# A change to a kernel

A Trainium2 kernel in raw Bass. Each change is traced through the code before it is run; then its result is given, and at the end why.

## The inputs

From the reference program:

~~~python
kernel_name = 'mk_adaln_d1_jaxref_r4_1a3681'
~~~

The reference program's inputs, by name, type and shape:

~~~text
L0_attn_x: float32 [1, 4096, 256]
L0_attn_Wq: float32 [16, 16, 16]
L0_attn_Wp: float32 [256, 256]
L0_attn_bp: float32 [256]
L0_ffn_ln_gamma: float32 [256]
L0_ffn_ln_beta: float32 [256]
L0_ffn_fc1_q: int32 [256, 1024]
L0_ffn_fc1_scales: float32 [2, 1024]
L0_ffn_fc1_bias: float32 [1024]
L0_ffn_fc2_q: int32 [1024, 256]
L0_ffn_fc2_scales: float32 [8, 256]
L0_ffn_fc2_bias: float32 [256]
L0_c: float32 [1, 256]
L0_wmod: float32 [256, 1536]
~~~

## The kernel

This version passes the check below. Parts that the changes do not touch are left out, as marked.

~~~python
from contextlib import ExitStack
import concourse.bass as bass
from concourse import mybir
F32, F16, BF16, I32 = mybir.dt.float32, mybir.dt.float16, mybir.dt.bfloat16, mybir.dt.int32
ALU = mybir.AluOpType
ACT = mybir.ActivationFunctionType
AX = mybir.AxisListType
P = 128
BANK = 512
N, D = 4096, 256
H, E = 16, 16
F = 1024
EPS = 1e-5
TILES = N // P
HALF = N // 2
DC = D // P
FT = F // P
GT = BANK // P
G = N // BANK
E1 = E + 1
KEEP = E - 2
KAPPA_BITS = 13
KAPPA = float(1 << KAPPA_BITS)
REACH = 120.0
Q_HEADS = 4
Q_GROUPS = H // Q_HEADS
GROUPS = G * Q_GROUPS
STEPS = TILES // 2
PAIRS = STEPS * Q_HEADS
S_RING, P_RING, K_RING = 3, 12, 4
K_STEPS = STEPS // 4
K_PAIRS = K_STEPS * Q_HEADS
FILL_K, FILL_Q, FILL_SHIFT = 16 * 8, 16 * 8, 16 * 2
RSQRT_STEPS = 12
ROUNDS = -(-GROUPS * PAIRS // S_RING)
FIRST = [-(-gg * PAIRS // S_RING) for gg in range(GROUPS + 1)]
TURN_ATT, PROJECT, TURN_Z2, UP, DOWN, PIECES = 0, 2, 6, 8, 24, 40
PARTS = [(0, 2), (2, 4)]
def places(gg):
    length = FIRST[gg + 1] - FIRST[gg]
    ahead = S_RING * FIRST[gg] - gg * PAIRS
    rounds = [1] + list(range(4 if ahead == 2 else 3, length, 2))
    return rounds if length == 22 else rounds[:-1]
def units(gg):
    spans, done = [], 0
    for r in range(FIRST[gg + 1] - FIRST[gg]):
        more = 0 if r < 2 else 1 if r in places(gg) else 2
        spans.append((done, done + more))
        done += more
    return spans
# ... lines 51 to 66 left out
PIECE_IN, TANH_IN, HIDDEN_IN = plan()
# ... lines 68 to 70 left out
class Scope:
    def __init__(self, ctx, nc, stage):
        self.nc, self.stage, self.stack = nc, stage, ctx.enter_context(ExitStack())
    def take(self, name, words):
        return self.stack.enter_context(self.nc.sbuf_tensor(f"{self.stage}_{name}", [P, words], F32))[:, :]
    def banks(self, name, n):
        return self.stack.enter_context(self.nc.psum_tensor(f"{self.stage}_{name}", [P, n, BANK], F32))[:, :, :]
    def close(self):
        self.stack.close()
def wait(eng, semaphore, value):
    if value > 0:
        eng.wait_ge(semaphore, value)
def keep_running(pe, bank, operand, times):
    for _ in range(times):
        pe.matmul(bank, operand, operand, start=True, stop=True)
def rsqrt_guess(dve, y, v, work, step, n):
    shifted, v_eps = work[:, 0, :], work[:, 2, :]
    k = n * RSQRT_STEPS
    dve.tensor_scalar(v_eps, v, EPS, None, ALU.add).then_inc(step, 1)
    dve.wait_ge(step, k + 1)
    dve.tensor_scalar(shifted.bitcast(I32), v_eps.bitcast(I32), 1, None, ALU.logical_shift_right).then_inc(step, 1)
# ... lines 92 to 94 left out
    square, v_eps = work[:, 1, :], work[:, 2, :]
# ... lines 96 to 103 left out
def rsqrt(dve, y, v, work, step, n):
    rsqrt_guess(dve, y, v, work, step, n)
    rsqrt_steps(dve, y, work, step, n, range(3))
    dve.wait_ge(step, (n + 1) * RSQRT_STEPS)
def adaln_layer(nc, x, wq_t, wp_t, bp, gamma, beta, fc1_q, fc1_s, fc1_b, fc2_q, fc2_s, fc2_b,
                c_in, wmod, eye, out):
    ctx = ExitStack()
    def sb(name, shape, dt=F32):
        return ctx.enter_context(nc.sbuf_tensor(name, shape, dt))
    def sem(name):
        return ctx.enter_context(nc.semaphore(name))
    with ctx:
        parts_dram = nc.dram_tensor("parts_dram", [2, D, N], F16, kind="Internal").ap()
        shift_dram = nc.dram_tensor("shift_dram", [2, H, N], F16, kind="Internal").ap()
        ident = sb("ident", [P, P])
# ... lines 119 to 122 left out
        w2 = sb("w2", [P, FT, D])
        wp = sb("wp", [P, DC, D])
        mod = sb("mod", [P, 4, D])
# ... lines 126 to 131 left out
        hidden = sb("hidden", [P, FT, BANK])
        z1 = sb("z1", [P, GT, D])
# ... lines 134 to 140 left out
        base = sb("base", [P, GT, D])[:, :, :]
# ... lines 142 to 234 left out
        FILL_MAX = 16 * 6
# ... lines 236 to 248 left out
        with nc.Block() as block:
            @block.sync
            def _(sp):
                sp.dma_start(silu_c[:, 0, :], c_in).then_inc(c_loaded, 16)
                for g in range(2):
                    sp.dma_start(x_in[:, GT * g:GT * g + GT, :], x_v[:, GT * g:GT * g + GT, :]).then_inc(x_loaded[g], 16)
                sp.dma_start(wq_rows, wq_t.rearrange("(k r) d e -> (r d) k e", k=DC)).then_inc(wq_in, 16)
                for g in range(2, G):
                    sp.dma_start(x_in[:, GT * g:GT * g + GT, :], x_v[:, GT * g:GT * g + GT, :]).then_inc(x_loaded[g], 16)
                sp.wait_ge(kappa_set, 1)
                for b in range(2):
                    for slot in range(K_RING):
                        sp.dma_start(keys[64 * b + 62:64 * b + 64, slot, :, :],
                                     kappa[0:2, :].rearrange("p (h n) -> p h n", h=Q_HEADS)).then_inc(kappa_in, 16)
                def stored(g):
                    sp.wait_ge(parts_stored[g % 2], (g // 2 + 1) * 16 * DC)
                for g in range(G):
                    sp.wait_ge(part_lo, g + 1)
                    for k in range(DC):
                        sp.dma_start(parts_dram[:, k * P:(k + 1) * P, g * BANK:(g + 1) * BANK].rearrange("s p n -> p s n"),
                                     q_parts[:, g % 2, :, k * BANK:(k + 1) * BANK]).then_inc(parts_stored[g % 2], 16)
                    if g == 1:
                        stored(0)
                        load_asks(sp, 0, 0)
                    if g >= 2:
                        stored(g - 1)
                        if g <= 4:
                            load_keys(sp, g - 2, 0)
                        else:
                            load_keys(sp, g - 5, 1)
                load_keys(sp, 3, 0)
                sp.wait_ge(fits_ready, 1)
                with sp.If(sp.value_load(fits[0:1, 0:1], min_val=0, max_val=1) == 0):
                    stored(G - 2)
                    stored(G - 1)
                    load_fall(sp, 0, 0)
                    sp.wait_ge(max_stacks, FILL_MAX)
                    load_fall(sp, 1, 1)
                    with sp.Fori(2, H) as h:
                        sp.wait_ge(row_scores, (h - 1) * (2 * TILES) + 1)
                        load_fall(sp, h, h % 2)
                    sp.wait_ge(max_stacks, FILL_MAX * H)
                sp.wait_ge(shift_split, 1)
                first_shifts(sp, 0)
                stored(G - 1)
                load_keys(sp, 3, 1)
                stored(G - 2)
            @block.gpsimd
            def _(pool):
                pool.memset(ones, 1.0).then_inc(c_step, 1)
                pool.memset(values[:, :, :, E:E1], 1.0).then_inc(ones_set, 1)
                pool.wait_ge(ones_set, 1)
            @block.scalar
            def _(act):
                wmod_v = wmod.rearrange("(k p) m -> p k m", p=P)
                act.dma_start(ident[:, :], eye).then_inc(const_in, 16)
                act.dma_start(wmod_sb[:, :, 0:2 * D], wmod_v[:, :, 0:2 * D]).then_inc(mod_in[0], 16)
                act.wait_ge(c_loaded, 16)
                act.activation(silu_c[:, 1, :], silu_c[:, 0, :], ACT.Exp, scale=-1.0).then_inc(c_exp, 1)
                def to_features(g):
                    act.wait_ge(z_turned, g + 1)
                    wait(act, q_tok_mm, g - 1)
                    for k in range(DC):
                        last = act.activation(h_feat[:, g % 2, k, :], ps_turn[:, k, :], ACT.Identity,
                                              bias=mod_col[:, k:k + 1], scale=mod_col[:, 2 + k:3 + k])
                    last.then_inc(h_ready, 1)
                act.dma_start(wmod_sb[:, :, 2 * D:], wmod_v[:, :, 2 * D:]).then_inc(mod_in[1], 16)
                act.wait_ge(col_ready, 2)
                to_features(0)
                act.wait_ge(gains_ready, 1)
                for g in range(G):
                    act.wait_ge(q_feat_mm, g + 1)
                    wait(act, parts_stored[g % 2], (g // 2) * (16 * DC))
                    act.activation(q_parts[:, g % 2, 0, :], ps_qf.rearrange("p k n -> p (k n)"), ACT.Copy, scale=double_gain)\
                       .then_inc(part_hi, 1)
                    if g + 1 < G:
                        to_features(g + 1)
                    act.wait_ge(part_hi, g + 1)
                    wait(act, norm_mm, g)
                    act.activation(squares.rearrange("p k n -> p (k n)"), q_parts[:, g % 2, 0, :], ACT.Square).then_inc(sq_ready, 1)
                    act.wait_ge(q_tok_mm, g + 1)
                    act.activation(values[:, g * GT:(g + 1) * GT, :, 0:E],
                                   ps_qt.rearrange("p b (t h e) -> p (b t) h e", h=H, e=E), ACT.Copy).then_inc(v_copied, 1)
                act.wait_ge(scale_ready, 1)
                for b in range(2):
                    act.activation(root[:, b, :], ps_norm[:, b, :], ACT.Sqrt, scale=top_scale).then_inc(root_done, 1)
                for i in range(2):
                    act.wait_ge(mod_mm, i + 1)
                    act.activation(mod[:, 2 * i:2 * i + 2, :], ps_qf[:, i, :].rearrange("p (s d) -> p s d", s=2), ACT.Copy).then_inc(mod_copied, 1)
                act.wait_ge(shift_split, 1)
                first_shifts(act, 1)
                act.activation(silu_c[:, 2, :], silu_c[:, 0, :], ACT.Exp)
# ... lines 341 to 350 left out
                def turn(g):
                    pe.wait_ge(z_ready, g + 1)
                    wait(pe, h_ready, g)
                    for k in range(DC):
                        for t in range(GT):
                            last = pe.transpose(ps_turn[:, k, t * P:(t + 1) * P], z_tok[:, g % 2, t, k * P:(k + 1) * P], ident[:, :])
                    last.then_inc(z_turned, 1)
# ... lines 358 to 428 left out
            def _(dve):
# ... lines 430 to 560 left out
                for b in range(2):
                    dve.wait_ge(root_done, b + 1)
                    dve.scalar_tensor_tensor(out=shift[:, b, :], in0=ps_norm[:, b, :], scalar=0.5 / KAPPA, in1=root[:, b, :],
                                             op0=ALU.mult, op1=ALU.add).then_inc(shift_ready, 1)
                    dve.wait_ge(shift_ready, b + 1)
                    dve.tensor_copy(shift_parts[:, 0, b, :], shift[:, b, :]).then_inc(hi_ready, 1)
                    dve.wait_ge(hi_ready, b + 1)
                    dve.tensor_tensor(shift_parts[:, 1, b, :], shift[:, b, :], shift_parts[:, 0, b, :], ALU.subtract).then_inc(shift_split, 1)
        a.close()
        a = Scope(ctx, nc, "attend")
# ... lines 571 to 573 left out
        att, x_now, x1, hid = tok("att"), tok("x_now"), tok("x1"), tok("hid")
        att_feat = a.take("att_feat", DC * BANK).rearrange("p (k n) -> p k n", k=DC)
        ffn_in = a.take("ffn_in", DC * BANK).rearrange("p (k n) -> p k n", k=DC)
        half_in = a.take("half_in", 2 * BANK).rearrange("p (r n) -> p r n", r=2)
        half_tanh = a.take("half_tanh", 2 * BANK).rearrange("p (r n) -> p r n", r=2)
        sums_sb = a.take("sums_sb", BANK)
        inverse = a.take("inverse", GT * Q_HEADS).rearrange("p (t h) -> p t h", t=GT)
        st2 = a.take("st2", GT * 6).rearrange("p (t s) -> p t s", t=GT)
        mo2 = a.take("mo2", 2 * GT * 2).rearrange("p (r t s) -> p r t s", r=2, t=GT)
        rs2 = a.take("rs2", 2 * GT).rearrange("p (r t) -> p r t", r=2)
        rsqrt_work2 = a.take("rsqrt_work2", 3 * GT).rearrange("p (s t) -> p s t", s=3)
        (sums_cleared, scores_ready, copied, exps_done, steps_done, sums_copied, sums_turned, inverse_ready,
         group_done) = (sem(n) for n in (
             "sums_cleared", "scores_ready", "copied", "exps_done", "steps_done", "sums_copied", "sums_turned",
             "inverse_ready", "group_done"))
        (xn_in, xb_ready, att_turned, af_ready, proj_mm, x1_ready, n_stats, n_mom, n_rstd, z1_ready, scaled, hid_ready,
         base_step, z2_ready, z2_turned, fi_ready, up_mm, half_ready, tanh_done, hidden_ready, down_mm, y_ready, y_stored,
         tail_turned, tail_in, tail_up, tail_hidden, tail_down, tail_base) = (sem(n) for n in (
             "xn_in", "xb_ready", "att_turned", "af_ready", "proj_mm", "x1_ready", "n_stats", "n_mom", "n_rstd", "z1_ready",
             "scaled", "hid_ready", "base_step", "z2_ready", "z2_turned", "fi_ready", "up_mm", "half_ready", "tanh_done",
             "hidden_ready", "down_mm", "y_ready", "y_stored", "tail_turned", "tail_in", "tail_up", "tail_hidden", "tail_down", "tail_base"))
        z2 = z1
        ps_scores = a.banks("scores", 2 * S_RING)
        ps_sums, ps_out = a.banks("sums", 1)[:, 0, :], a.banks("out", 1)[:, 0, :]
        projected = [ps_scores[:, 0, 0:D], ps_scores[:, 3, 0:D], ps_out[:, 0:D], ps_out[:, D:2 * D]]
        summed = [ps_scores[:, 5, :]] + [ps_scores[:, 3, :]] * (len(PARTS) - 2) + [ps_out]
        def wide(v):
            return v.unsqueeze(1).broadcast_to([P, GT, D])
        def place(n, pairs=1):
            first = 2 * (n % P_RING)
            return probs[:, first:first + 2 * pairs, :]
        def place_free(eng, n):
            if n >= P_RING:
                eng.wait_ge(steps_done, (n - P_RING) // Q_HEADS + 1)
        def load_x(eng, o):
            eng.dma_start(x_now, x_v[:, o * GT:(o + 1) * GT, :]).then_inc(xn_in, 16)
        def store_y(eng, o, lo, hi):
            eng.dma_start(out_v[:, o * GT + lo:o * GT + hi, :], base[:, lo:hi, :]).then_inc(y_stored, 16)
        with nc.Block() as block:
            @block.sync
            def _(sp):
                for part in range(2):
                    for q in range(4):
                        sp.dma_start(shift_dram[part].rearrange("h (b q n) -> q h b n", b=2, q=4)[q],
                                     shift_parts[32 * q:32 * q + H, part, :, :]).then_inc(shift_stored, 16)
                for group in range(1, Q_GROUPS):
                    load_asks(sp, 0, group)
                sp.dma_start(w1_int, fc1_q.rearrange("(k p) f -> p k f", p=P)).then_inc(weights_in, 16)
                sp.dma_start(w2_int, fc2_q.rearrange("(k p) f -> p k f", p=P)).then_inc(weights_in, 16)
                sp.dma_start(wp[:, :, :], wp_t.rearrange("(k p) f -> p k f", p=P)).then_inc(weights_in, 16)
                sp.dma_start(w1_scale, fc1_s.partition_broadcast(P)).then_inc(weights_in, 16)
                sp.dma_start(w2_scale, fc2_s.partition_broadcast(P)).then_inc(weights_in, 16)
                sp.dma_start(bp_ga[:, :], bp.partition_broadcast(P)).then_inc(weights_in, 16)
                sp.dma_start(b2_gb[:, :], fc2_b.partition_broadcast(P)).then_inc(weights_in, 16)
                sp.dma_start(gamma_col[:, :], gamma).then_inc(weights_in, 16)
                sp.dma_start(beta_col[:, :], beta).then_inc(weights_in, 16)
                sp.dma_start(b1_col[:, :], fc1_b).then_inc(weights_in, 16)
                load_x(sp, 0)
                sp.wait_ge(shift_stored, 16 * 8)
                for part in range(4 * GROUPS):
                    sp.wait_ge(scores_ready, K_PAIRS * (part + 1))
                    if part + K_RING < 4 * GROUPS:
                        load_keys(sp, part + K_RING, 0)
                        load_keys(sp, part + K_RING, 1)
                    c, within = divmod(part, 4 * Q_GROUPS)
                    if within % 4 == 3 and c + 1 < G:
                        load_asks(sp, c + 1, within // 4)
                        load_shifts(sp, c + 1, within // 4)
                    if within == 0 and c > 1:
                        sp.wait_ge(y_ready, 2 * (c - 2) + 2)
                        store_y(sp, c - 2, 2, GT)
                    if within == 8 and c > 0:
                        sp.wait_ge(x1_ready, 2 * c)
                        load_x(sp, c)
                    if within == 14 and c > 0:
                        sp.wait_ge(y_ready, 2 * (c - 1) + 1)
                        store_y(sp, c - 1, 0, 2)
                sp.wait_ge(y_ready, 2 * (G - 2) + 2)
                store_y(sp, G - 2, 2, GT)
                for part, (lo, hi) in enumerate(PARTS):
                    sp.wait_ge(y_ready, 2 * (G - 1) + part + 1)
                    store_y(sp, G - 1, lo, hi)
                sp.wait_ge(y_stored, 16 * (2 * (G - 1) + len(PARTS)))
            @block.scalar
            def _(act):
                scale = ctx.enter_context(act.register("exp_scale"))
                act.reg_load(scale, exp_scale[0:1, 0:1].bitcast(I32))
                def tanh(o, f):
                    act.wait_ge(half_ready, FT * o + f + 1)
                    wait(act, hidden_ready, FT * o + f - 1)
                    act.activation(half_tanh[:, f % 2, :], half_in[:, f % 2, :], ACT.Tanh).then_inc(tanh_done, 1)
                for at in range(ROUNDS):
                    n = S_RING * at
                    act.wait_ge(scores_ready, n + 2)
                    place_free(act, n + 1)
                    act.activation(place(n, 2), ps_scores[:, 0:4, :], ACT.Exp, scale=scale).then_inc(exps_done, 1)
                    if at in TANH_IN:
                        tanh(*TANH_IN[at])
                    if at + 1 < ROUNDS:
                        act.wait_ge(copied, at + 1)
                        act.activation(place(n + 2), place(n + 2), ACT.Exp, scale=scale).then_inc(exps_done, 1)
                for part, (lo, hi) in enumerate(PARTS):
                    cols, width = slice(lo * P, hi * P), (hi - lo) * P
                    act.wait_ge(tail_turned, part + 1)
                    for k in range(DC):
                        act.activation(ffn_in[:, k, cols], ps_scores[:, 4, k * width:(k + 1) * width], ACT.Identity,
                                       bias=beta_col[:, k:k + 1], scale=gamma_col[:, k:k + 1]).then_inc(tail_in, 1)
                    for f in range(FT):
                        act.wait_ge(tail_up, FT * part + f + 1)
                        act.activation(hidden[:, f, cols], ps_scores[:, f % 3, 0:width], ACT.Silu, bias=b1_col[:, f:f + 1]).then_inc(tail_hidden, 1)
            @block.tensor
            def _(pe):
                pe.wait_ge(kappa_in, 16 * 8)
                pe.wait_ge(shift0_in, 16 * 4)
                def scores(n):
# ... lines 689 to 697 left out
                    if n >= S_RING:
                        pe.wait_ge(copied, n // S_RING) if i == 2 else pe.wait_ge(exps_done, exps_with(n - S_RING))
                    for b in range(2):
                        rows, col = slice(64 * b, 64 * b + 64), (j % K_STEPS) * P
# ... lines 702 to 704 left out
                def weigh(gg, unit):
                    j, b = divmod(unit, 2)
                    if unit == 0:
                        pe.wait_ge(sums_cleared, 1) if gg == 0 else pe.wait_ge(group_done, gg)
                    if b == 0:
                        pe.wait_ge(exps_done, exps_with(gg * PAIRS + Q_HEADS * j + Q_HEADS - 1))
                    for hq in range(Q_HEADS):
                        last = pe.matmul(ps_sums[32 * hq:32 * hq + E1, :], values[:, j + STEPS * b, (gg % Q_GROUPS) * Q_HEADS + hq, :],
                                         place(gg * PAIRS + Q_HEADS * j + hq)[:, b, :], start=(unit == 0), stop=(unit == 2 * STEPS - 1))
                    if b == 1:
                        last.then_inc(steps_done, 1)
                def by_columns(to, held, moved, start, stop):
                    for q in range(4):
                        last = pe.matmul(to[32 * q:32 * q + 32, :], held[:, 32 * q:32 * q + 32], moved, start=start, stop=stop)
                    return last
                def turn(bank, source):
                    for t in range(GT):
                        for q in range(4):
                            last = pe.matmul(bank[32 * q:32 * q + 32, t * P:(t + 1) * P],
                                             source(t)[:, 32 * q:32 * q + 32], ident[:, :], start=True, stop=True)
                    return last
                def turn_sums(gg):
                    pe.wait_ge(sums_copied, gg + 1)
                    turn(ps_sums, lambda t: sums_sb[:, t * P:(t + 1) * P]).then_inc(sums_turned, 1)
                def turn_att(o, k, bank):
                    turn(bank, lambda t: att[:, t, k * P:(k + 1) * P]).then_inc(att_turned, 1)
                def project(t, to, ks=range(DC)):
                    for k in ks:
                        last = by_columns(to, att_feat[:, k, t * P:(t + 1) * P], wp[:, k, :], k == 0, k == DC - 1)
                    if DC - 1 in ks:
                        last.then_inc(proj_mm, 1)
                def turn_z2(k, bank):
                    turn(bank, lambda t: z2[:, t, k * P:(k + 1) * P]).then_inc(z2_turned, 1)
                def up(f, k, bank):
                    last = by_columns(bank, w1[:, k, f * P:(f + 1) * P], ffn_in[:, k, :], k == 0, k == DC - 1)
                    if k == DC - 1:
                        last.then_inc(up_mm, 1)
                def down(t, f, to):
                    last = by_columns(to, hidden[:, f, t * P:(t + 1) * P], w2[:, f, :], f == 0, f == FT - 1)
                    if f == FT - 1:
                        last.then_inc(down_mm, 1)
                def out_piece(o, s):
                    if TURN_ATT <= s < TURN_ATT + DC:
                        k = s - TURN_ATT
                        if k == 0:
                            wait(pe, y_ready, 2 * o)
                            pe.wait_ge(group_done, Q_GROUPS * o + 2)
                        else:
                            pe.wait_ge(af_ready, 2 * o + 1)
                            pe.wait_ge(group_done, Q_GROUPS * o + 4)
                        turn_att(o, k, ps_out)
                    elif PROJECT <= s < PROJECT + GT:
                        t = s - PROJECT
                        if t == 0:
                            pe.wait_ge(w_step, 4)
                            pe.wait_ge(af_ready, 2 * o + 2)
                        elif t == 2:
                            pe.wait_ge(x1_ready, 2 * o + 1)
                        project(t, ps_out[:, (t % 2) * D:(t % 2 + 1) * D])
                    elif TURN_Z2 <= s < TURN_Z2 + DC:
                        k = s - TURN_Z2
                        pe.wait_ge(z2_ready, o + 1) if k == 0 else pe.wait_ge(fi_ready, 2 * o + 1)
                        turn_z2(k, ps_out)
                    elif UP <= s < UP + DC * FT:
                        f, k = divmod(s - UP, DC)
                        if s == UP:
                            pe.wait_ge(w_step, 8 + FT)
                            pe.wait_ge(fi_ready, 2 * o + 2)
                        elif k == 0:
                            pe.wait_ge(half_ready, FT * o + f)
                        up(f, k, ps_out)
                    elif DOWN <= s < DOWN + GT * FT // 2:
                        t, pair = divmod(s - DOWN, FT // 2)
                        if s == DOWN:
                            pe.wait_ge(half_ready, FT * o + FT)
                        if t == 0:
                            pe.wait_ge(hidden_ready, FT * o + 2 * pair + 2)
                        elif t == 2 and pair == 0:
                            pe.wait_ge(y_ready, 2 * o + 1)
                        for f in (2 * pair, 2 * pair + 1):
                            down(t, f, ps_out[:, (t % 2) * D:(t % 2 + 1) * D])
# ... lines 786 to 800 left out
                pe.wait_ge(copied, ROUNDS - 1)
                pe.wait_ge(group_done, Q_GROUPS * o + 2)
                turn_att(o, 0, ps_scores[:, 4, :])
                for unit in range(units(GROUPS - 1)[-1][1], 2 * STEPS):
                    weigh(GROUPS - 1, unit)
                pe.wait_ge(af_ready, 2 * o + 1)
                pe.wait_ge(y_ready, 2 * o)
                for t in range(3):
                    project(t, projected[t], [0])
                turn_sums(GROUPS - 1)
                pe.wait_ge(group_done, GROUPS)
                turn_att(o, 1, ps_scores[:, 5, :])
                pe.wait_ge(af_ready, 2 * o + 2)
                for t in range(3):
                    project(t, projected[t], [1])
                project(3, projected[3])
                keep_running(pe, ps_scores[:, 1, 0:P], ident[:, :], 40)
                for part, (lo, hi) in enumerate(PARTS):
                    cols, width = slice(lo * P, hi * P), (hi - lo) * P
                    pe.wait_ge(z2_ready, o + part + 1)
                    wait(pe, tail_in, DC * part)
                    for k in range(DC):
                        for t in range(lo, hi):
                            col = k * width + (t - lo) * P
                            last = by_columns(ps_scores[:, 4, col:col + P], z2[:, t, k * P:(k + 1) * P], ident[:, :], True, True)
                    last.then_inc(tail_turned, 1)
                    pe.wait_ge(tail_in, DC * (part + 1))
                    for f in range(FT):
                        wait(pe, tail_hidden, FT * part + f - 2)
                        for k in range(DC):
                            last = by_columns(ps_scores[:, f % 3, 0:width], w1[:, k, f * P:(f + 1) * P], ffn_in[:, k, cols],
                                              k == 0, k == DC - 1)
                        last.then_inc(tail_up, 1)
                    for t in range(lo, hi):
                        for f in range(FT):
                            if t == lo:
                                pe.wait_ge(tail_hidden, FT * part + f + 1)
                            last = by_columns(summed[part][:, (t - lo) * D:(t - lo + 1) * D],
                                              hidden[:, f, t * P:(t + 1) * P], w2[:, f, :], f == 0, f == FT - 1)
                    last.then_inc(tail_down, 1)
            @block.vector
            def _(dve):
                def copy_sums(gg):
                    dve.wait_ge(steps_done, STEPS * (gg + 1))
                    dve.tensor_copy(sums_sb, ps_sums).then_inc(sums_copied, 1)
                def divide(gg):
                    c, group = divmod(gg, Q_GROUPS)
                    turned = ps_sums.rearrange("p (t h e) -> p t h e", t=GT, h=Q_HEADS)
                    dve.wait_ge(sums_turned, gg + 1)
                    dve.reciprocal(inverse, turned[:, :, :, E]).then_inc(inverse_ready, 1)
                    dve.wait_ge(inverse_ready, gg + 1)
                    if c > 0 and group == 0:
                        dve.wait_ge(att_turned, 2 * c)
                    cols = slice(group * Q_HEADS * E, (group + 1) * Q_HEADS * E)
                    dve.tensor_tensor(att[:, :, cols].rearrange("p t (h e) -> p t h e", h=Q_HEADS), turned[:, :, :, 0:E],
                                      inverse.unsqueeze(3).broadcast_to([P, GT, Q_HEADS, E]), ALU.mult).then_inc(group_done, 1)
                def take_att(o, k, bank):
                    dve.wait_ge(att_turned, 2 * o + k + 1)
                    dve.tensor_copy(att_feat[:, k, :], bank).then_inc(af_ready, 1)
                def residual(o, b, bank):
                    dve.wait_ge(proj_mm, GT * o + 2 * b + 2)
                    if b == 0:
                        dve.wait_ge(xb_ready, o + 1)
                        wait(dve, base_step, 3 * o)
                    dve.tensor_tensor(x1[:, 2 * b:2 * b + 2, :], bank.rearrange("p (t d) -> p t d", d=D),
                                      x_now[:, 2 * b:2 * b + 2, :], ALU.add).then_inc(x1_ready, 1)
                def copy_scores(n):
                    dve.wait_ge(scores_ready, n + 1)
                    place_free(dve, n)
                    dve.tensor_copy(place(n), ps_scores[:, 4:6, :]).then_inc(copied, 1)
                def add_bias(o):
                    dve.wait_ge(xn_in, 16 * (o + 1))
                    dve.tensor_tensor(x_now, x_now, wide(bp_ga[:, :]), ALU.add).then_inc(xb_ready, 1)
                def base_of(o, i):
                    if i == 0:
                        wait(dve, y_stored, 32 * o)
                        if o == 0:
                            dve.wait_ge(shift_stored, 16 * 8)
                        dve.tensor_tensor(base, hid, wide(mod[:, 3, :]), ALU.mult).then_inc(base_step, 1)
                    else:
                        dve.wait_ge(base_step, 3 * o + i)
                        dve.tensor_tensor(base, base, [wide(b2_gb[:, :]), x1][i - 1], ALU.add).then_inc(base_step, 1)
                def bn_stats(src, tiles, done=False):
                    for t in tiles:
                        last = dve.bn_stats(st2[:, t, :], src[:, t, :])
                    if done:
                        last.then_inc(n_stats, 1)
                def bn_aggr(r, n):
                    dve.wait_ge(n_stats, n + 1)
                    for t in range(GT):
                        last = dve.bn_aggr(mo2[:, r, t, :], st2[:, t, :])
# ... lines 892 to 970 left out
                def modulation(part):
# ... lines 972 to 979 left out
                    elif part == 2:
                        dve.wait_ge(mod_step, 4)
                        dve.scalar_tensor_tensor(out=gates, in0=negated, scalar=0.25, in1=sign, op0=ALU.max, op1=ALU.mult).then_inc(mod_step, 1)
                        dve.tensor_scalar(mod[:, 2, :], mod[:, 2, :], 1.0, None, ALU.add).then_inc(mod_step, 1)
                    else:
                        dve.wait_ge(mod_step, 6)
                        dve.tensor_scalar(sign[:, 0, :], mod[:, 3, :], 0.5, None, ALU.mult).then_inc(mod_step, 1)
                        dve.wait_ge(mod_step, 7)
                def weights(part):
                    if part == 0:
                        dve.wait_ge(weights_in, 160)
                        dve.tensor_tensor(bp_ga[:, :], bp_ga[:, :], mod[:, 0, :], ALU.mult).then_inc(w_step, 1)
                        dve.tensor_tensor(b2_gb[:, :], b2_gb[:, :], sign[:, 0, :], ALU.mult).then_inc(w_step, 1)
                    elif part == 1:
                        for k in range(DC):
                            dve.tensor_tensor(wp[:, k, :], wp[:, k, :], mod[:, 0, :], ALU.mult).then_inc(w_step, 1)
                    elif part in (2, 3):
                        k = part - 2
                        dve.scalar_tensor_tensor(out=w1[:, k, :], in0=w1_int[:, k, :], scalar=-128.0, in1=w1_scale[:, k, :],
                                                 op0=ALU.add, op1=ALU.mult).then_inc(w_step, 1)
                    elif part in (4, 5):
                        rows = slice((part - 4) * FT // 2, (part - 3) * FT // 2)
                        dve.scalar_tensor_tensor(out=w2[:, rows, :], in0=w2_int[:, rows, :], scalar=-128.0, in1=w2_scale[:, rows, :],
                                                 op0=ALU.add, op1=ALU.mult).then_inc(w_step, 1)
                    else:
                        dve.wait_ge(w_step, [8, 12][part - 6])
                        for k in range((part - 6) * FT // 2, (part - 5) * FT // 2):
                            dve.tensor_tensor(w2[:, k, :], w2[:, k, :], sign[:, 0, :], ALU.mult).then_inc(w_step, 1)
                for gg in range(GROUPS):
                    c, group = divmod(gg, Q_GROUPS)
# ... lines 1010 to 1024 left out
                            base_of(c - 1, (r - 14) // 2)
                        if gg == 0 and 4 <= r < 8:
                            modulation(r - 4)
                        if gg == 1 and 4 <= r < 12:
                            weights(r - 4)
                        if (group, r) == (3, 12):
                            add_bias(c)
                o = G - 1
                take_att(o, 0, ps_scores[:, 4, :])
                copy_sums(GROUPS - 1)
                divide(GROUPS - 1)
                take_att(o, 1, ps_scores[:, 5, :])
                def wide_part(v, part):
                    lo, hi = PARTS[part]
                    return v.unsqueeze(1).broadcast_to([P, hi - lo, D])
                def stats_of_part(src, part, r):
                    n = 2 * o + 2 * part + r
                    lo, hi = PARTS[part]
                    for t in range(lo, hi):
                        last = dve.bn_stats(st2[:, t, :], src[:, t, :])
                    last.then_inc(n_stats, 1)
                    dve.wait_ge(n_stats, n + 1)
                    for t in range(lo, hi):
                        last = dve.bn_aggr(mo2[:, r, t, :], st2[:, t, :])
                    last.then_inc(n_mom, 1)
                    dve.wait_ge(n_mom, n + 1)
                    rsqrt(dve, rs2[:, r, lo:hi], mo2[:, r, lo:hi, 1], rsqrt_work2[:, :, lo:hi], n_rstd, n)
                def scaled_part(to, src, part, r):
                    for t in range(*PARTS[part]):
                        last = dve.tensor_scalar(to[:, t, :], src[:, t, :], mo2[:, r, t, 0:1], rs2[:, r, t:t + 1], ALU.subtract, ALU.mult)
                    return last
                dve.wait_ge(z2_turned, 2 * o)
                dve.wait_ge(base_step, 3 * o)
                dve.wait_ge(xb_ready, o + 1)
                for part, (lo, hi) in enumerate(PARTS):
                    tiles = slice(lo, hi)
                    dve.wait_ge(proj_mm, GT * o + hi)
                    for t in range(lo, hi):
                        last = dve.tensor_tensor(x1[:, t, :], projected[t], x_now[:, t, :], ALU.add)
                    last.then_inc(x1_ready, 1)
                    dve.wait_ge(x1_ready, 2 * o + part + 1)
                    stats_of_part(x1, part, 0)
                    scaled_part(z1, x1, part, 0).then_inc(z1_ready, 1)
                    dve.wait_ge(z1_ready, part + 1)
                    dve.tensor_tensor(hid[:, tiles, :], z1[:, tiles, :], wide_part(mod[:, 2, :], part), ALU.mult).then_inc(scaled, 1)
                    dve.wait_ge(scaled, 2 * o + part + 1)
                    dve.tensor_tensor(hid[:, tiles, :], hid[:, tiles, :], wide_part(mod[:, 1, :], part), ALU.add).then_inc(hid_ready, 1)
                    dve.wait_ge(hid_ready, 2 * o + part + 1)
                    stats_of_part(hid, part, 1)
                    scaled_part(z2, hid, part, 1).then_inc(z2_ready, 1)
                dve.wait_ge(y_stored, 32 * o)
                for part, (lo, hi) in enumerate(PARTS):
                    tiles = slice(lo, hi)
                    dve.tensor_tensor(base[:, tiles, :], hid[:, tiles, :], wide_part(mod[:, 3, :], part), ALU.mult).then_inc(tail_base, 1)
                    dve.wait_ge(tail_base, 3 * part + 1)
                    dve.tensor_tensor(base[:, tiles, :], base[:, tiles, :], wide_part(b2_gb[:, :], part), ALU.add).then_inc(tail_base, 1)
                    dve.wait_ge(tail_base, 3 * part + 2)
                    dve.tensor_tensor(base[:, tiles, :], base[:, tiles, :], x1[:, tiles, :], ALU.add).then_inc(tail_base, 1)
                    dve.wait_ge(tail_base, 3 * part + 3)
                    dve.wait_ge(tail_down, part + 1)
                    dve.tensor_tensor(base[:, tiles, :], summed[part][:, 0:(hi - lo) * D].rearrange("p (t d) -> p t d", d=D),
                                      base[:, tiles, :], ALU.add).then_inc(y_ready, 1)
_INS = ['L0_attn_x', 'L0_attn_Wq', 'L0_attn_Wp', 'L0_attn_bp', 'L0_ffn_ln_gamma', 'L0_ffn_ln_beta', 'L0_ffn_fc1_q',
        'L0_ffn_fc1_scales', 'L0_ffn_fc1_bias', 'L0_ffn_fc2_q', 'L0_ffn_fc2_scales', 'L0_ffn_fc2_bias', 'L0_c', 'L0_wmod']
def kernel(**inputs):
    import numpy as np
    import concourse.bacc as bacc
    from concourse.bass_utils import run_bass_kernel_spmd
    arrays = {name: np.ascontiguousarray(inputs[name]) for name in _INS}
    arrays["L0_attn_Wq"] = np.ascontiguousarray(arrays["L0_attn_Wq"].transpose(0, 2, 1))
    arrays["L0_attn_Wp"] = np.ascontiguousarray(arrays["L0_attn_Wp"].T)
# ... lines 1096 to 1099 left out
    args = [nc.dram_tensor(name, a.shape, mybir.dt.from_np(a.dtype), kind="ExternalInput").ap() for name, a in arrays.items()]
    out = nc.dram_tensor("out", (1, N, D), F32, kind="ExternalOutput").ap()
# ... lines 1102 to 1105 left out
~~~

## The check

Each version is built for the chip and then run in the instruction-level simulator with its race detector on. The run must end, and the outputs must be finite and agree with the reference within bounds. A version can fail by a data race, a semaphore race, a deadlock, NaN or inf, wrong values, a read of memory that it has not written, or a refusal by the build. The simulator fills memory that was never written with NaN and refuses most reads of bytes that still belong to an earlier tile.

## Change 1, to the kernel above

~~~diff
--- before.py
+++ after.py
@@ -36,6 +36,7 @@
 FIRST = [-(-gg * PAIRS // S_RING) for gg in range(GROUPS + 1)]
 TURN_ATT, PROJECT, TURN_Z2, UP, DOWN, PIECES = 0, 2, 6, 8, 24, 40
 PARTS = [(0, 2), (2, 4)]
+LAST_STORES = [(0, 2), (2, 3), (3, 4)]
 def places(gg):
     length = FIRST[gg + 1] - FIRST[gg]
     ahead = S_RING * FIRST[gg] - gg * PAIRS
@@ -582,16 +583,17 @@
         mo2 = a.take("mo2", 2 * GT * 2).rearrange("p (r t s) -> p r t s", r=2, t=GT)
         rs2 = a.take("rs2", 2 * GT).rearrange("p (r t) -> p r t", r=2)
         rsqrt_work2 = a.take("rsqrt_work2", 3 * GT).rearrange("p (s t) -> p s t", s=3)
+        minus_half, v_eps = a.take("minus_half", GT), a.take("v_eps", 2 * GT).rearrange("p (r t) -> p r t", r=2)
         (sums_cleared, scores_ready, copied, exps_done, steps_done, sums_copied, sums_turned, inverse_ready,
          group_done) = (sem(n) for n in (
              "sums_cleared", "scores_ready", "copied", "exps_done", "steps_done", "sums_copied", "sums_turned",
              "inverse_ready", "group_done"))
         (xn_in, xb_ready, att_turned, af_ready, proj_mm, x1_ready, n_stats, n_mom, n_rstd, z1_ready, scaled, hid_ready,
          base_step, z2_ready, z2_turned, fi_ready, up_mm, half_ready, tanh_done, hidden_ready, down_mm, y_ready, y_stored,
-         tail_turned, tail_in, tail_up, tail_hidden, tail_down, tail_base) = (sem(n) for n in (
+         tail_turned, tail_in, tail_up, tail_hidden, tail_down, tail_base, halves_set, tail_mom, tail_eps, tail_rstd, tail_centred) = (sem(n) for n in (
              "xn_in", "xb_ready", "att_turned", "af_ready", "proj_mm", "x1_ready", "n_stats", "n_mom", "n_rstd", "z1_ready",
              "scaled", "hid_ready", "base_step", "z2_ready", "z2_turned", "fi_ready", "up_mm", "half_ready", "tanh_done",
-             "hidden_ready", "down_mm", "y_ready", "y_stored", "tail_turned", "tail_in", "tail_up", "tail_hidden", "tail_down", "tail_base"))
+             "hidden_ready", "down_mm", "y_ready", "y_stored", "tail_turned", "tail_in", "tail_up", "tail_hidden", "tail_down", "tail_base", "halves_set", "tail_mom", "tail_eps", "tail_rstd", "tail_centred"))
         z2 = z1
         ps_scores = a.banks("scores", 2 * S_RING)
         ps_sums, ps_out = a.banks("sums", 1)[:, 0, :], a.banks("out", 1)[:, 0, :]
@@ -650,10 +652,21 @@
                         store_y(sp, c - 1, 0, 2)
                 sp.wait_ge(y_ready, 2 * (G - 2) + 2)
                 store_y(sp, G - 2, 2, GT)
-                for part, (lo, hi) in enumerate(PARTS):
-                    sp.wait_ge(y_ready, 2 * (G - 1) + part + 1)
+                for i, (lo, hi) in enumerate(LAST_STORES):
+                    sp.wait_ge(y_ready, 2 * (G - 1) + i + 1)
                     store_y(sp, G - 1, lo, hi)
-                sp.wait_ge(y_stored, 16 * (2 * (G - 1) + len(PARTS)))
+                sp.wait_ge(y_stored, 16 * (2 * (G - 1) + len(LAST_STORES)))
+            @block.gpsimd
+            def _(pool):
+                pool.memset(minus_half, -0.5).then_inc(halves_set, 1)
+                pool.wait_ge(halves_set, 1)
+                for n in range(2 * len(PARTS)):
+                    part, r = divmod(n, 2)
+                    tiles = slice(*PARTS[part])
+                    pool.wait_ge(tail_mom, n + 1)
+                    pool.tensor_scalar(v_eps[:, r, tiles], mo2[:, r, tiles, 1], 1.0, EPS, ALU.mult, ALU.add).then_inc(tail_eps, 1)
+                    pool.wait_ge(tail_eps, n + 1)
+                    pool.tensor_tensor(rs2[:, r, tiles], v_eps[:, r, tiles], minus_half[:, tiles], ALU.pow).then_inc(tail_rstd, 1)
             @block.scalar
             def _(act):
                 scale = ctx.enter_context(act.register("exp_scale"))
@@ -674,8 +687,8 @@
                         act.activation(place(n + 2), place(n + 2), ACT.Exp, scale=scale).then_inc(exps_done, 1)
                 for part, (lo, hi) in enumerate(PARTS):
                     cols, width = slice(lo * P, hi * P), (hi - lo) * P
-                    act.wait_ge(tail_turned, part + 1)
                     for k in range(DC):
+                        act.wait_ge(tail_turned, DC * part + k + 1)
                         act.activation(ffn_in[:, k, cols], ps_scores[:, 4, k * width:(k + 1) * width], ACT.Identity,
                                        bias=beta_col[:, k:k + 1], scale=gamma_col[:, k:k + 1]).then_inc(tail_in, 1)
                     for f in range(FT):
@@ -717,8 +730,8 @@
                     for q in range(4):
                         last = pe.matmul(to[32 * q:32 * q + 32, :], held[:, 32 * q:32 * q + 32], moved, start=start, stop=stop)
                     return last
-                def turn(bank, source):
-                    for t in range(GT):
+                def turn(bank, source, tiles=range(GT)):
+                    for t in tiles:
                         for q in range(4):
                             last = pe.matmul(bank[32 * q:32 * q + 32, t * P:(t + 1) * P],
                                              source(t)[:, 32 * q:32 * q + 32], ident[:, :], start=True, stop=True)
@@ -807,37 +820,49 @@
                 pe.wait_ge(y_ready, 2 * o)
                 for t in range(3):
                     project(t, projected[t], [0])
-                turn_sums(GROUPS - 1)
-                pe.wait_ge(group_done, GROUPS)
-                turn_att(o, 1, ps_scores[:, 5, :])
+                for part, (lo, hi) in enumerate(PARTS):
+                    pe.wait_ge(sums_copied, GROUPS + part)
+                    turn(ps_sums, lambda t: sums_sb[:, t * P:(t + 1) * P], range(lo, hi)).then_inc(sums_turned, 1)
+                for part, (lo, hi) in enumerate(PARTS):
+                    pe.wait_ge(group_done, GROUPS + part)
+                    turn(ps_scores[:, 5, :], lambda t: att[:, t, P:2 * P], range(lo, hi)).then_inc(att_turned, 1)
                 pe.wait_ge(af_ready, 2 * o + 2)
-                for t in range(3):
+                for t in range(2):
                     project(t, projected[t], [1])
+                pe.wait_ge(af_ready, 2 * o + 3)
+                project(2, projected[2], [1])
                 project(3, projected[3])
-                keep_running(pe, ps_scores[:, 1, 0:P], ident[:, :], 40)
-                for part, (lo, hi) in enumerate(PARTS):
-                    cols, width = slice(lo * P, hi * P), (hi - lo) * P
+                keep_running(pe, ps_scores[:, 1, 0:P], ident[:, :], 22)
+                def turn_part(part):
+                    lo, hi = PARTS[part]
+                    width = (hi - lo) * P
                     pe.wait_ge(z2_ready, o + part + 1)
-                    wait(pe, tail_in, DC * part)
                     for k in range(DC):
+                        wait(pe, tail_in, DC * part - DC + k + 1 if part else 0)
                         for t in range(lo, hi):
                             col = k * width + (t - lo) * P
                             last = by_columns(ps_scores[:, 4, col:col + P], z2[:, t, k * P:(k + 1) * P], ident[:, :], True, True)
-                    last.then_inc(tail_turned, 1)
-                    pe.wait_ge(tail_in, DC * (part + 1))
+                        last.then_inc(tail_turned, 1)
+                turn_part(0)
+                for part, (lo, hi) in enumerate(PARTS):
+                    cols, width = slice(lo * P, hi * P), (hi - lo) * P
                     for f in range(FT):
                         wait(pe, tail_hidden, FT * part + f - 2)
                         for k in range(DC):
+                            if f == 0:
+                                pe.wait_ge(tail_in, DC * part + k + 1)
                             last = by_columns(ps_scores[:, f % 3, 0:width], w1[:, k, f * P:(f + 1) * P], ffn_in[:, k, cols],
                                               k == 0, k == DC - 1)
                         last.then_inc(tail_up, 1)
+                    if part + 1 < len(PARTS):
+                        turn_part(part + 1)
                     for t in range(lo, hi):
                         for f in range(FT):
                             if t == lo:
                                 pe.wait_ge(tail_hidden, FT * part + f + 1)
                             last = by_columns(summed[part][:, (t - lo) * D:(t - lo + 1) * D],
                                               hidden[:, f, t * P:(t + 1) * P], w2[:, f, :], f == 0, f == FT - 1)
-                    last.then_inc(tail_down, 1)
+                        last.then_inc(tail_down, 1)
             @block.vector
             def _(dve):
                 def copy_sums(gg):
@@ -1031,28 +1056,35 @@
                             add_bias(c)
                 o = G - 1
                 take_att(o, 0, ps_scores[:, 4, :])
-                copy_sums(GROUPS - 1)
-                divide(GROUPS - 1)
-                take_att(o, 1, ps_scores[:, 5, :])
+                dve.wait_ge(steps_done, STEPS * GROUPS)
+                for lo, hi in PARTS:
+                    cols = slice(lo * P, hi * P)
+                    dve.tensor_copy(sums_sb[:, cols], ps_sums[:, cols]).then_inc(sums_copied, 1)
+                turned = ps_sums.rearrange("p (t h e) -> p t h e", t=GT, h=Q_HEADS)
+                heads = slice((Q_GROUPS - 1) * Q_HEADS * E, D)
+                for part, (lo, hi) in enumerate(PARTS):
+                    dve.wait_ge(sums_turned, GROUPS + part)
+                    dve.reciprocal(inverse[:, lo:hi, :], turned[:, lo:hi, :, E]).then_inc(inverse_ready, 1)
+                    dve.wait_ge(inverse_ready, GROUPS + part)
+                    dve.tensor_tensor(att[:, lo:hi, heads].rearrange("p t (h e) -> p t h e", h=Q_HEADS), turned[:, lo:hi, :, 0:E],
+                                      inverse[:, lo:hi, :].unsqueeze(3).broadcast_to([P, hi - lo, Q_HEADS, E]), ALU.mult).then_inc(group_done, 1)
+                for part, (lo, hi) in enumerate(PARTS):
+                    cols = slice(lo * P, hi * P)
+                    dve.wait_ge(att_turned, 2 * o + 2 + part)
+                    dve.tensor_copy(att_feat[:, 1, cols], ps_scores[:, 5, cols]).then_inc(af_ready, 1)
                 def wide_part(v, part):
                     lo, hi = PARTS[part]
                     return v.unsqueeze(1).broadcast_to([P, hi - lo, D])
                 def stats_of_part(src, part, r):
-                    n = 2 * o + 2 * part + r
-                    lo, hi = PARTS[part]
-                    for t in range(lo, hi):
+                    n = 2 * part + r
+                    for t in range(*PARTS[part]):
                         last = dve.bn_stats(st2[:, t, :], src[:, t, :])
                     last.then_inc(n_stats, 1)
-                    dve.wait_ge(n_stats, n + 1)
-                    for t in range(lo, hi):
+                    dve.wait_ge(n_stats, 2 * o + n + 1)
+                    for t in range(*PARTS[part]):
                         last = dve.bn_aggr(mo2[:, r, t, :], st2[:, t, :])
-                    last.then_inc(n_mom, 1)
-                    dve.wait_ge(n_mom, n + 1)
-                    rsqrt(dve, rs2[:, r, lo:hi], mo2[:, r, lo:hi, 1], rsqrt_work2[:, :, lo:hi], n_rstd, n)
-                def scaled_part(to, src, part, r):
-                    for t in range(*PARTS[part]):
-                        last = dve.tensor_scalar(to[:, t, :], src[:, t, :], mo2[:, r, t, 0:1], rs2[:, r, t:t + 1], ALU.subtract, ALU.mult)
-                    return last
+                    last.then_inc(tail_mom, 1)
+                    dve.wait_ge(tail_mom, n + 1)
                 dve.wait_ge(z2_turned, 2 * o)
                 dve.wait_ge(base_step, 3 * o)
                 dve.wait_ge(xb_ready, o + 1)
@@ -1064,26 +1096,37 @@
                     last.then_inc(x1_ready, 1)
                     dve.wait_ge(x1_ready, 2 * o + part + 1)
                     stats_of_part(x1, part, 0)
-                    scaled_part(z1, x1, part, 0).then_inc(z1_ready, 1)
-                    dve.wait_ge(z1_ready, part + 1)
-                    dve.tensor_tensor(hid[:, tiles, :], z1[:, tiles, :], wide_part(mod[:, 2, :], part), ALU.mult).then_inc(scaled, 1)
-                    dve.wait_ge(scaled, 2 * o + part + 1)
-                    dve.tensor_tensor(hid[:, tiles, :], hid[:, tiles, :], wide_part(mod[:, 1, :], part), ALU.add).then_inc(hid_ready, 1)
+                    for t in range(lo, hi):
+                        last = dve.scalar_tensor_tensor(out=hid[:, t, :], in0=x1[:, t, :], scalar=mo2[:, 0, t, 0:1], in1=mod[:, 2, :],
+                                                        op0=ALU.subtract, op1=ALU.mult)
+                    last.then_inc(tail_centred, 1)
+                    dve.wait_ge(tail_centred, part + 1)
+                    dve.wait_ge(tail_rstd, 2 * part + 1)
+                    for t in range(lo, hi):
+                        last = dve.scalar_tensor_tensor(out=hid[:, t, :], in0=hid[:, t, :], scalar=rs2[:, 0, t:t + 1], in1=mod[:, 1, :],
+                                                        op0=ALU.mult, op1=ALU.add)
+                    last.then_inc(hid_ready, 1)
                     dve.wait_ge(hid_ready, 2 * o + part + 1)
                     stats_of_part(hid, part, 1)
-                    scaled_part(z2, hid, part, 1).then_inc(z2_ready, 1)
+                    dve.wait_ge(tail_rstd, 2 * part + 2)
+                    for t in range(lo, hi):
+                        last = dve.tensor_scalar(z2[:, t, :], hid[:, t, :], mo2[:, 1, t, 0:1], rs2[:, 1, t:t + 1], ALU.subtract, ALU.mult)
+                    last.then_inc(z2_ready, 1)
                 dve.wait_ge(y_stored, 32 * o)
-                for part, (lo, hi) in enumerate(PARTS):
-                    tiles = slice(lo, hi)
+                for part in range(len(PARTS)):
+                    tiles = slice(*PARTS[part])
                     dve.tensor_tensor(base[:, tiles, :], hid[:, tiles, :], wide_part(mod[:, 3, :], part), ALU.mult).then_inc(tail_base, 1)
                     dve.wait_ge(tail_base, 3 * part + 1)
                     dve.tensor_tensor(base[:, tiles, :], base[:, tiles, :], wide_part(b2_gb[:, :], part), ALU.add).then_inc(tail_base, 1)
                     dve.wait_ge(tail_base, 3 * part + 2)
                     dve.tensor_tensor(base[:, tiles, :], base[:, tiles, :], x1[:, tiles, :], ALU.add).then_inc(tail_base, 1)
-                    dve.wait_ge(tail_base, 3 * part + 3)
-                    dve.wait_ge(tail_down, part + 1)
-                    dve.tensor_tensor(base[:, tiles, :], summed[part][:, 0:(hi - lo) * D].rearrange("p (t d) -> p t d", d=D),
-                                      base[:, tiles, :], ALU.add).then_inc(y_ready, 1)
+                dve.wait_ge(tail_base, 3 * len(PARTS))
+                for lo, hi in LAST_STORES:
+                    part = lo // 2
+                    cols = slice((lo - 2 * part) * D, (hi - 2 * part) * D)
+                    dve.wait_ge(tail_down, hi)
+                    dve.tensor_tensor(base[:, lo:hi, :], summed[part][:, cols].rearrange("p (t d) -> p t d", d=D),
+                                      base[:, lo:hi, :], ALU.add).then_inc(y_ready, 1)
 _INS = ['L0_attn_x', 'L0_attn_Wq', 'L0_attn_Wp', 'L0_attn_bp', 'L0_ffn_ln_gamma', 'L0_ffn_ln_beta', 'L0_ffn_fc1_q',
         'L0_ffn_fc1_scales', 'L0_ffn_fc1_bias', 'L0_ffn_fc2_q', 'L0_ffn_fc2_scales', 'L0_ffn_fc2_bias', 'L0_c', 'L0_wmod']
 def kernel(**inputs):
~~~

### Trace

1. Hunks in diff order.
- `LAST_STORES` gives three final stores.
- New `minus_half` (4 words), `v_eps` (8 words) and five semaphores.
- SP waits for `y_ready` 15, 16, 17 and for a final `y_stored` of 16·17.
- A gpsimd block computes `rs2` from `mo2`.
- ACT waits for `tail_turned` once per k; `turn` gains `tiles`.
- PE splits the last sums turn (bank `ps_sums`) and the last att turn (`ps_scores` bank 5) in two. `af_ready` goes to 2o+3 and the filler to 22. `turn_part(1)` moves between up and down, and `tail_turned` is raised per k, `tail_down` per t.
- DVE splits the sums copy, divide and att copy by tile pair. The first norm (`x1` to `hid`) becomes `scalar_tensor_tensor`, and both norms take rstd from gpsimd. The last adds follow `LAST_STORES`.

2. Constants: G = 8, o = 7, Q_GROUPS = 4, GROUPS = 32, DC = 2, FT = 8, GT = 4. Earlier groups leave `sums_copied`, `sums_turned`, `inverse_ready` and `group_done` at 31. The new pairs raise each to 32 and 33, matching `GROUPS + part`. `att_turned` is 15 after `turn_att(o, 0, ...)`, then 16 and 17; DVE waits for `2 * o + 2 + part` = 16, 17. `af_ready` goes 15, 16, 17 and PE waits for 16, then 17. The counts agree.

3. The sums exchange, by engine. DVE issues `tensor_copy(sums_sb[:, cols], ps_sums[:, cols])` for columns 0:256 (`sums_copied` = 32), then for 256:512 (33). PE passes `pe.wait_ge(sums_copied, GROUPS + part)` at 32, then `turn(ps_sums, ..., range(0, 2))` writes columns 0:256 in all four quadrants. Can the second copy still be reading? The value 32 says only that the first copy completed, and no PE wait before this turn asks for 33. So DVE reads `ps_sums` while PE writes it. The byte ranges are disjoint, but `ps_sums` is one bank of 512 fp32.

4. Is a disjoint half enough? The Trainium skill's PSUM page says a TensorE write and a VectorE read in the same bank and quadrant collide, disjoint columns included; it raises an error and gives the reader wrong data. It asks for guarding by bank and quadrant. Both accesses cover partitions 0 to 127, so they share all four quadrants. The old code had one copy, one increment, then the whole turn; that ordering is gone.

5. The same bank one step later. PE raises `sums_turned` to 32 after tiles 0, 1 and needs only `sums_copied` 33 for tiles 2, 3. DVE at 32 runs `reciprocal(inverse[:, 0:2, :], turned[:, 0:2, :, E])` and then the multiply, both reading `ps_sums`. PE writes columns 256:512 meanwhile; 33 was reached before DVE even began its wait for `sums_turned`. No line separates them.

6. Bank 5: DVE raises `group_done` to 32 and 33 before its att copies. PE turns tiles 0, 1 (`att_turned` 16), then tiles 2, 3 after `group_done` 33. DVE at 16 copies `ps_scores[:, 5, 0:256]` while PE may write 256:512. Unordered in one bank again.

7. Bank 4 in the tail. `turn_part(0)` raises `tail_turned` to 1 after k = 0; the wait before k = 1 is `wait(pe, tail_in, 0)`, which is skipped. ACT at 1 reads `ps_scores[:, 4, 0:256]` while PE writes 256:512. For part 1, k = 1 waits for `tail_in` 2, reached in part 0, so ACT's read at `tail_turned` 3 is not protected either.

8. The last bank: `summed[1]` is `ps_out`. After t = 2 `tail_down` is 3 and DVE adds from columns 0:256; PE goes straight on to t = 3 in 256:512 with no wait. Part 0 is clean, because DVE waits for `tail_down` 2 and part 1 writes `ps_out`, not bank 5.

9. Is the up ring reused too early? Part 1, f = 0 waits for `tail_hidden` 6, while bank 0 was last read by part 0's f = 6, which needs 7. The down loop of part 0 has already waited for 8 on PE. Closed. `turn_part(1)` overwrites bank 4 after the f = 0 waits on `tail_in` 1 and 2, so part 0's reads are finished.

10. gpsimd chain. `minus_half` is written and waited through `halves_set` before use. `mo2` comes from DVE; `pool.wait_ge(tail_mom, n + 1)` covers n = 0..3. `v_eps` is written under `tail_eps`, and `rs2` under `tail_rstd`, which DVE awaits as 1, 2 and 3, 4. All operands are SBUF. The Trainium skill does not say whether `pow` is accepted here. `n_stats` stands at 14 and the wait `2 * o + n + 1` starts at 15.

11. Norm algebra: (x − mean)·mod2, then ·rstd + mod1, equals the old formula. `hid` in place is ordered by `tail_centred`; its earlier base reads are covered by `dve.wait_ge(base_step, 3 * o)`. `z2` overwrites the z1 buffer after `z2_turned` 14. `st2` is reused only after `tail_mom`.

12. Projection: tiles 0, 1 read columns 0:256 of `att_feat[:, 1]` after `af_ready` 16, tile 2 after 17. Tile 2's open group in `ps_out` is closed before tile 3's `start=True` touches that bank, so accumulation survives.

13. Deadlock and stores: `turn_part(1)` needs `z2_ready` 9, which DVE reaches using `proj_mm` and gpsimd only. `base` tiles are added after `tail_base` 6, and each store follows its own `y_ready`. No cycle appears. `load_asks` and other left-out parts are not needed for this.

14. Weighing: counts, values and the gpsimd handoff close. Five places leave two engines unordered in one PSUM bank and the same quadrants. The first met is `ps_sums`, between DVE's second half copy and PE's first half turn, and no wait forbids that overlap on any schedule. The forecast is a race report on a PSUM bank. The remaining doubt is whether the detector counts disjoint columns of one bank.

Verdict before the run: it fails with a data race (chance of passing: 14 in 100).

### Result

The version failed with a data race.

~~~text
PsumBankConflict: PSUM bank conflict (core 0): PE WRITE(attend_sums) and the earlier DVE READ(attend_sums) both use PSUM bank 6, partitions 0-31, and nothing orders them: the earlier instruction is DVE instruction #1542 and engine PE is only synchronized with DVE instructions through #1541.
Prior Instruction I-23706 : DVE TensorCopy out=[dt.float32@attend_sums_sb_set+256:[[512, 128], [1, 256]]] in=[dt.float32@attend_sums_set+256:[[512, 128], [1, 256]]]  update:S[sums_copied]++1
Current Instruction I-19975 :  PE Matmult wait:S[sums_copied]>=32 out=[dt.float32@attend_sums_set:[[512, 32], [1, 128]]] in=[dt.float32@ident_set:[[128, 128], [1, 128]], dt.float32@attend_sums_sb_set:[[512, 128], [1, 32]]] start_tensor_calc=True stop_tensor_calc=True tile_size=(128, 32) tile_position=(0, 0) 
~~~

## Trying a fix

Step 3 found it: DVE #1542, the `+256` half copy, reads `attend_sums` bank 6 while PE's turn waits only for `sums_copied>=32`. Steps 5 to 8 name the same slip. Separate banks, already free there, order every pair and keep the halves; extra waits would serialise them.

~~~diff
--- before.py
+++ after.py
@@ -599,5 +599,5 @@
         ps_sums, ps_out = a.banks("sums", 1)[:, 0, :], a.banks("out", 1)[:, 0, :]
         projected = [ps_scores[:, 0, 0:D], ps_scores[:, 3, 0:D], ps_out[:, 0:D], ps_out[:, D:2 * D]]
-        summed = [ps_scores[:, 5, :]] + [ps_scores[:, 3, :]] * (len(PARTS) - 2) + [ps_out]
+        summed = [ps_scores[:, 5, :], ps_scores[:, 5, :], ps_out, ps_sums]
         def wide(v):
             return v.unsqueeze(1).broadcast_to([P, GT, D])
@@ -690,5 +690,5 @@
                     for k in range(DC):
                         act.wait_ge(tail_turned, DC * part + k + 1)
-                        act.activation(ffn_in[:, k, cols], ps_scores[:, 4, k * width:(k + 1) * width], ACT.Identity,
+                        act.activation(ffn_in[:, k, cols], ps_scores[:, 4 - k, k * width:(k + 1) * width], ACT.Identity,
                                        bias=beta_col[:, k:k + 1], scale=gamma_col[:, k:k + 1]).then_inc(tail_in, 1)
                     for f in range(FT):
@@ -823,8 +823,8 @@
                 for part, (lo, hi) in enumerate(PARTS):
                     pe.wait_ge(sums_copied, GROUPS + part)
-                    turn(ps_sums, lambda t: sums_sb[:, t * P:(t + 1) * P], range(lo, hi)).then_inc(sums_turned, 1)
+                    turn(ps_scores[:, 1 + part, :], lambda t: sums_sb[:, t * P:(t + 1) * P], range(lo, hi)).then_inc(sums_turned, 1)
                 for part, (lo, hi) in enumerate(PARTS):
                     pe.wait_ge(group_done, GROUPS + part)
-                    turn(ps_scores[:, 5, :], lambda t: att[:, t, P:2 * P], range(lo, hi)).then_inc(att_turned, 1)
+                    turn(ps_scores[:, 4 + part, :], lambda t: att[:, t, P:2 * P], range(lo, hi)).then_inc(att_turned, 1)
                 pe.wait_ge(af_ready, 2 * o + 2)
                 for t in range(2):
@@ -842,5 +842,5 @@
                         for t in range(lo, hi):
                             col = k * width + (t - lo) * P
-                            last = by_columns(ps_scores[:, 4, col:col + P], z2[:, t, k * P:(k + 1) * P], ident[:, :], True, True)
+                            last = by_columns(ps_scores[:, 4 - k, col:col + P], z2[:, t, k * P:(k + 1) * P], ident[:, :], True, True)
                         last.then_inc(tail_turned, 1)
                 turn_part(0)
@@ -861,5 +861,5 @@
                             if t == lo:
                                 pe.wait_ge(tail_hidden, FT * part + f + 1)
-                            last = by_columns(summed[part][:, (t - lo) * D:(t - lo + 1) * D],
+                            last = by_columns(summed[t][:, (t - lo) * D:(t - lo + 1) * D],
                                               hidden[:, f, t * P:(t + 1) * P], w2[:, f, :], f == 0, f == FT - 1)
                         last.then_inc(tail_down, 1)
@@ -1061,7 +1061,7 @@
                     cols = slice(lo * P, hi * P)
                     dve.tensor_copy(sums_sb[:, cols], ps_sums[:, cols]).then_inc(sums_copied, 1)
-                turned = ps_sums.rearrange("p (t h e) -> p t h e", t=GT, h=Q_HEADS)
                 heads = slice((Q_GROUPS - 1) * Q_HEADS * E, D)
                 for part, (lo, hi) in enumerate(PARTS):
+                    turned = ps_scores[:, 1 + part, :].rearrange("p (t h e) -> p t h e", t=GT, h=Q_HEADS)
                     dve.wait_ge(sums_turned, GROUPS + part)
                     dve.reciprocal(inverse[:, lo:hi, :], turned[:, lo:hi, :, E]).then_inc(inverse_ready, 1)
@@ -1072,5 +1072,5 @@
                     cols = slice(lo * P, hi * P)
                     dve.wait_ge(att_turned, 2 * o + 2 + part)
-                    dve.tensor_copy(att_feat[:, 1, cols], ps_scores[:, 5, cols]).then_inc(af_ready, 1)
+                    dve.tensor_copy(att_feat[:, 1, cols], ps_scores[:, 4 + part, cols]).then_inc(af_ready, 1)
                 def wide_part(v, part):
                     lo, hi = PARTS[part]
@@ -1126,5 +1126,5 @@
                     cols = slice((lo - 2 * part) * D, (hi - 2 * part) * D)
                     dve.wait_ge(tail_down, hi)
-                    dve.tensor_tensor(base[:, lo:hi, :], summed[part][:, cols].rearrange("p (t d) -> p t d", d=D),
+                    dve.tensor_tensor(base[:, lo:hi, :], summed[lo][:, cols].rearrange("p (t d) -> p t d", d=D),
                                       base[:, lo:hi, :], ALU.add).then_inc(y_ready, 1)
 _INS = ['L0_attn_x', 'L0_attn_Wq', 'L0_attn_Wp', 'L0_attn_bp', 'L0_ffn_ln_gamma', 'L0_ffn_ln_beta', 'L0_ffn_fc1_q',
~~~

Each overlapping pair now has two banks: sums turns 1 and 2, att turns 4 and 5, tail turns 4 and 3, last tiles `ps_out` and `ps_sums`. Earlier readers are finished through `exps_done`, `af_ready`, `sums_copied` and `z2_ready`. No count or allocation changes. The risks are a missed bank reader, likely none, and gpsimd's `pow`, whose values the first fault may have hidden. A pass is likely. Chance of passing: 83 in 100.

The patched version passed the check.

The patch cures the fault: the run found no conflict in the eight-bank layout, every half and per-k increment remains, and no wait was added or overlap given up; it was not run on a chip. Steps 5 to 8 were mended in the same run, so no hunk is proven alone. "Separate banks ... order every pair" is false: they leave the pairs unordered and remove the shared bank. That banks 1 and 2 are free rests partly on the left-out `exps_with`.

## Why change 1 failed

The rule that decides the case is the one on the Trainium skill's PSUM page: two engines must be ordered per bank and quadrant, not per address, so disjoint columns give no protection. In the passing kernel one `copy_sums` covered the whole bank, and `turn_sums` waited for its single increment.

A chip would be harmed if the accesses overlap: the same page reports `PSUM_COLLISION` and mostly wrong data for the colliding reader.

The trace in hindsight. The forecast was right. Step 3 decided it, naming the reported pair, and step 4 supplied the rule. One false clause: step 5, "33 was reached before DVE even began its wait". The copy raises 33 on completion, and no DVE wait asks for 33 before the wait for `sums_turned` 32. The overlap in step 5 does not depend on it.

The result settles step 14's doubt: disjoint columns of one bank count. Step 10's doubt about `pow` is settled for this check, since the patched version keeps that line and passed.

The further conflicts of steps 5 to 8 were not reported, because the run stopped at the first.

To carry over. When a copy or turn of one PSUM bank is split into halves with an increment each, check that every access by another engine to any column of that bank and quadrant is ordered before or after each half, or place the accesses that may overlap in different banks.
